# Gated causal cross-attention and block-quantised linear layer over 32 batches

A Trainium2 kernel in raw Bass, and a series of changes to it. Each change is traced through the code, then its result is given.

Each of the 36 steps runs sixteen slots, and five pipeline stages keep up to five batches in flight. In a slot TensorE computes one head's scores, transposes an earlier head's probabilities and runs some parts of the projection units listed in `UNITS`. These units share four PSUM banks, and `free_bank` makes each new owner wait for the owner four places earlier. ScalarE writes the rounded high halves and the exponentials, VectorE the low halves, row maxima, normalisation and residual sums, and GpSimd divides probabilities and rescales blocks, while the sync queue loads inputs, stacks q and k and stores outputs. Counting semaphores order the engines, and step 1 also transposes the five weights through buffers that later hold x tiles, values and probabilities.

## The inputs

The reference program's inputs, by name, type and shape:

~~~text
x: float32 [32, 256, 512]
ctx_1024: float32 [32, 256, 512]
g_xattn: float32 [1]
g_ffn: float32 [1]
L0_xattn_w_q: float32 [512, 512]
L0_xattn_b_q: float32 [512]
L0_xattn_w_k: float32 [512, 512]
L0_xattn_b_k: float32 [512]
L0_xattn_w_v: float32 [512, 512]
L0_xattn_b_v: float32 [512]
L0_xattn_w_o: float32 [512, 512]
L0_xattn_b_o: float32 [512]
L0_ffn_weight: float32 [512, 512]
L0_ffn_bias: float32 [512]
~~~

## The kernel

This version passes the check below.

~~~python
from contextlib import ExitStack
import concourse.bass as bass
from concourse import mybir
F32 = mybir.dt.float32
F32R = mybir.dt.float32r
BF16 = mybir.dt.bfloat16
F8 = mybir.dt.float8e4
ALU = mybir.AluOpType
ACT = mybir.ActivationFunctionType
AX = mybir.AxisListType
P = 128
HEADS = 16
LN_EPS = 1e-5
FP6_MAX = 7.5
SCALE_MIN = 1e-30
FP6_BLOCK = 32
MASKED = 1e37
GRID = 2.0 ** -6
TIE = 2.0 ** -20
SLOTS = HEADS
GROUP = 4
PT_LAG = 3
AV_HEADS = 2 * GROUP
AV_SLOT = 3
AV_STEPS = 3
UNITS = [("cT", 0, 1), ("cT", 1, 1), ("q", 1, 2), ("dT", 0, 4), ("k", 0, 1), ("dT", 1, 4), ("f", 0, 4), ("xT", 0, 1),
         ("f", 1, 4), ("xT", 1, 1), ("o", 0, 3), ("o", 1, 3), ("q", 0, 1), ("v", 0, 1), ("k", 1, 1), ("v", 1, 1)]
LAST_O = ((1, ("dT", 0)), (4, ("dT", 1)), (4, ("o", 0)), (5, ("o", 1)), (9, ("f", 0)), (10, ("f", 1)))
BANKS = 4
PARTS = {"cT": 1, "xT": 1, "dT": 1, "q": 4, "k": 4, "v": 4, "o": 4, "f": 4}
SLOT_PARTS = (2, 4, 4, 0, 2, 5, 4, 2, 3, 4, 3, 3, 3, 3, 2, 2)
WEIGHT_SLOTS = {"k": (1, (0, 0, 0, 0)), "q": (1, (0, 0, 0, 0)), "v": (1, (6, 9, 9, 9)), "o": (1, (10, 12, 12, 13)),
                "f": (1, (13, 14, 14, 14))}
BIAS_SLOT = 1
ADD_SLOT = 14
WSCALE_SLOT = 8
ROUND_SLOT = 11
STAGES = 5
XB_SLOTS = (9, 12)
LN1_SLOT = 6
XN_SLOTS = (2, 3)
X_RING = 5
P_RING = 4
def fused_kernel(nc, x, ctx_in, g_xattn, g_ffn, w_q, b_q, w_k, b_k, w_v, b_v, w_o, b_o, w_f, b_f, out):
    B, S, D = x.shape
    T = S // P
    KC = D // P
    DK = D // HEADS
    NB = D // FP6_BLOCK
    SCALE = -float(DK) ** -0.5
    STEPS = B + STAGES - 1
    WEIGHTS = "kqvof"
    w_dram = dict(zip(WEIGHTS, (w_k, w_q, w_v, w_o, w_f)))
    STACK_DMAS = 3 * GROUP // 2
    assert T == 2 and GROUP * DK == P and KC * GROUP == HEADS
    def live(b):
        return not isinstance(b, int) or 0 <= b < B
    usual = [(u, part) for u, (kind, _, _) in enumerate(UNITS) for part in range(PARTS[kind])]
    slot_of = [s for s in range(SLOTS) for _ in range(SLOT_PARTS[s])]
    assert len(usual) == len(slot_of)
    lag_of = {(kind, half): lag for kind, half, lag in UNITS}
    work = {}
    for i in range(STEPS):
        if i == B + 2:
            for s, (kind, half) in LAST_O:
                work.setdefault((i, s), []).extend((kind, half, i - lag_of[kind, half], p) for p in range(PARTS[kind]))
        else:
            for (u, part), s in zip(usual, slot_of):
                kind, half, lag = UNITS[u]
                if live(i - lag):
                    work.setdefault((i, s), []).append((kind, half, i - lag, part))
    taken = []
    for i in range(STEPS):
        for s in range(SLOTS):
            if s == AV_SLOT and live(i - AV_STEPS):
                taken += [("av", r, i - AV_STEPS) for r in range(2)]
            taken += [(kind, half, b) for kind, half, b, part in work.get((i, s), ()) if part == 0]
            if (i, s) == (1, ADD_SLOT):
                taken.append(("bias", 0, 0))
    place_of = {who: n for n, who in enumerate(taken)}
    def at(i, n):
        return isinstance(i, int) and i == n
    def some(n):
        return not isinstance(n, int) or n > 0
    with ExitStack() as es:
        def sb(name, shape, dt=F32):
            return es.enter_context(nc.sbuf_tensor(name, shape, dt))
        def pb(name):
            return es.enter_context(nc.psum_tensor(name, [P, 512], F32))
        def sem(name):
            return es.enter_context(nc.semaphore(name))
        w_hi = {n: sb(f"w{n}_hi", [P, KC, D], F32R) for n in WEIGHTS}
        w_lo = {n: sb(f"w{n}_lo", [P, KC, D], F32R) for n in WEIGHTS}
        ident = sb("ident", [P, P])
        causal = sb("causal", [P, 2 * P], BF16)
        minus_half = sb("minus_half", [P, T])
        gates = sb("gates", [P, 2])
        gate = sb("gate", [P, 2])
        bias_q = sb("bias_q", [P, KC])
        bias_k = sb("bias_k", [P, KC])
        bias_v = sb("bias_v", [P, KC])
        add_o = sb("add_o", [P, D])
        add_f = sb("add_f", [P, D])
        xs_yz = sb("xs_yz", [P, X_RING + 1, T, D])
        xs, yz = xs_yz[:, :X_RING], xs_yz[:, X_RING]
        cs = sb("cs", [P, T, D])
        xn = sb("xn", [P, T, D])
        aT_hi = sb("aT_hi", [P, KC, S], F32R)
        aT_lo = sb("aT_lo", [P, KC, S], F32R)
        cT_hi = sb("cT_hi", [P, KC, S], F32R)
        cT_lo = sb("cT_lo", [P, KC, S], F32R)
        q_hi = sb("q_hi", [P, 2, S], F32R)
        q_lo = sb("q_lo", [P, 2, S], F32R)
        k_hi = sb("k_hi", [P, 2, S], F32R)
        k_lo = sb("k_lo", [P, 2, S], F32R)
        q_stack = sb("q_stack", [3 * DK, HEADS, S], F32R)
        k_stack = sb("k_stack", [3 * DK, HEADS, S], F32R)
        vs = sb("vs", [P, 2, T, D])
        all_probs = sb("all_probs", [P, P_RING + HEADS, 3 * P])
        probs = all_probs[:, :P_RING, :]
        probsT = all_probs[:, P_RING:, :]
        neg_max = sb("neg_max", [P, 2, T, HEADS])
        den = sb("den", [P, 2, T, HEADS])
        rden = sb("rden", [P, 2, T, HEADS])
        oT_hi = sb("oT_hi", [P, KC, S], F32R)
        oT_lo = sb("oT_lo", [P, KC, S], F32R)
        y8 = sb("y8", [P, T, D], F8)
        stats1 = sb("stats1", [P, T, 6])
        mom1 = sb("mom1", [P, T, 2])
        var1 = sb("var1", [P, T])
        rstd1 = sb("rstd1", [P, T])
        stats2 = sb("stats2", [P, T, 6])
        mom2 = sb("mom2", [P, T, 2])
        var2 = sb("var2", [P, T])
        rstd2 = sb("rstd2", [P, T])
        amax = sb("amax", [P, T * NB])
        blk = sb("blk", [P, T * NB])
        blk_inv = sb("blk_inv", [P, T * NB])
        blk_up = sb("blk_up", [P, T * NB])
        free = all_probs[:, :, :].rearrange("p h k -> p (h k)")
        x_places = xs[:, 2:4].rearrange("p r t d -> p (r t) d")
        raw = {"k": vs[:, :, :, :].rearrange("p n t d -> p (n t) d"), "q": x_places,
               "v": free[:, :KC * D].rearrange("p (c d) -> p c d", c=KC),
               "o": x_places, "f": xs_yz[:, X_RING - 1:].rearrange("p r t d -> p (r t) d")}
        wf_rows = raw["f"].rearrange("p c d -> p (c d)")
        w8_rows = free[:, KC * D:KC * D + KC * D // 4].bitcast(F8)
        wmax, wblk, wblk_inv, wblk_up = (free[:, KC * D + KC * D // 4 + n * KC * NB:][:, :KC * NB] for n in range(4))
        weight_scale = {"q": SCALE, "k": 1.0, "v": 1.0, "o": gate[:, 0:1], "f": gate[:, 1:2]}
        proj = [pb(f"proj{n}") for n in range(BANKS)]
        s_ps = [pb(f"s_ps{n}") for n in range(2)]
        pT_ps = [pb(f"pT_ps{n}") for n in range(2)]
        weight_ps = s_ps + pT_ps
        consts = sem("consts")
        ident_ok = sem("ident_ok")
        small_in = sem("small_in")
        raw_in = {w: [sem(f"raw_{w}_in{n}") for n in range(2)] for w in WEIGHTS}
        added_in = sem("added_in")
        gate_ok = sem("gate_ok")
        wT_done = sem("wT_done")
        whi_ok = sem("whi_ok")
        wlo_ok = sem("wlo_ok")
        wscale_ok = sem("wscale_ok")
        wz_ok = sem("wz_ok")
        w8_ok = sem("w8_ok")
        wd_ok = sem("wd_ok")
        bv_hi_ok = sem("bv_hi_ok")
        bv_lo_ok = sem("bv_lo_ok")
        addo_done = sem("addo_done")
        add_ok = sem("add_ok")
        x_in = sem("x_in")
        c_in = sem("c_in")
        out_moved = sem("out_moved")
        stacked = {k: [[sem(f"{k}_stacked{n}_{e}") for e in range(2)] for n in range(2)] for k in "qk"}
        st1 = sem("st1")
        mo1 = sem("mo1")
        va1 = sem("va1")
        rs1 = sem("rs1")
        xn_ok = sem("xn_ok")
        xb_ok = sem("xb_ok")
        st2, mo2, va2, rs2 = sem("st2"), sem("mo2"), sem("va2"), sem("rs2")
        done = {k: sem(f"{k}_done") for k in ("xT", "cT", "dT", "q", "k", "v", "o", "f")}
        hi_ok = {k: sem(f"{k}_hi_ok") for k in ("xT", "cT", "dT", "q", "k", "oT")}
        left = {k: sem(f"{k}_left") for k in ("xT", "cT", "dT", "q", "k", "v", "o", "f")}
        s_done = sem("s_done")
        max_ok = sem("max_ok")
        p_ok = sem("p_ok")
        rden_ok = sem("rden_ok")
        div_ok = sem("div_ok")
        pT_done = sem("pT_done")
        pT_even = sem("pT_even")
        pT_odd = sem("pT_odd")
        av_done = sem("av_done")
        olo_ok = sem("olo_ok")
        y_ok = sem("y_ok")
        amax_ok = sem("amax_ok")
        blk_ok = sem("blk_ok")
        inv_ok = sem("inv_ok")
        z_ok = [sem(f"z_ok{t}") for t in range(T)]
        y8_ok = [sem(f"y8_ok{t}") for t in range(T)]
        xd_ok = sem("xd_ok")
        xf_ok = sem("xf_ok")
        def batch_of(t, b):
            return t[bass.ds(b, 1), :, :].rearrange("o (t p) d -> p (o t) d", p=P)
        def wide(a, n):
            return a.unsqueeze(2).to_broadcast([P, a.shape[1], n])
        def blocks(a):
            return a.rearrange("p (n w) -> p n w", w=FP6_BLOCK)
        def column(b):
            return b.rearrange("(c p) -> p c", p=P)
        def across(b):
            return b.partition_broadcast(P)
        def for_steps(step):
            for i in range(STEPS):
                step(i, i)
        def weight_chunks(i, slot):
            for n, w in enumerate(WEIGHTS):
                for c, its_slot in enumerate(WEIGHT_SLOTS[w][1]):
                    if at(i, WEIGHT_SLOTS[w][0]) and slot == its_slot:
                        yield KC * n + c, w, c
        def place(ph, lag):
            return (ph - lag) % X_RING
        def side(ph, lag):
            return (ph - lag) % 2
        def transposed_head(i, s):
            lag = 2 if s >= PT_LAG else 3
            return lag, i - lag, (s - PT_LAG) % SLOTS
        def finished(i, s, ago=1):
            n = SLOTS * i + s - ago
            for kind, half, b, part in work.get((n // SLOTS, n % SLOTS), ()):
                if part == PARTS[kind] - 1:
                    yield kind, half, b
        def bank_of(kind, half, b):
            return proj[place_of[kind, half, b] % BANKS]
        def bank_before(kind, half, b):
            n = place_of[kind, half, b] - BANKS
            return taken[n] if n >= 0 else None
        block = es.enter_context(nc.Block())
        @block.sync
        def _(sp):
            def load_weight(w):
                for n, arrived in enumerate(raw_in[w]):
                    cols = slice(n * D // 2, (n + 1) * D // 2)
                    sp.dma_start(raw[w][:, :, cols],
                                 w_dram[w][:, cols].rearrange("(c p) d -> p c d", p=P)).then_inc(arrived, 16)
            def load_first():
                load_weight("k")
                load_weight("q")
                for t, src in ((gates[:, 0:1], g_xattn), (gates[:, 1:2], g_ffn)):
                    sp.dma_start(t, across(src)).then_inc(small_in, 16)
                for t, src in ((bias_q, b_q), (bias_k, b_k), (bias_v, b_v)):
                    sp.dma_start(t[:, :], column(src), allow_slow_non_contiguous=True).then_inc(small_in, 16)
            def load_last():
                for n, arrived in enumerate(raw_in["f"]):
                    sp.dma_start(raw["f"][:, 2 * n:2 * n + 2, :],
                                 w_f[n * S:(n + 1) * S, :].rearrange("(c p) d -> p c d", p=P)).then_inc(arrived, 16)
                load_weight("v")
                for t, src in ((add_o, b_o), (add_f, b_f)):
                    sp.dma_start(t[:, :], across(src)).then_inc(added_in, 16)
                sp.wait_ge(wT_done, KC * (WEIGHTS.index("q") + 1))
                load_weight("o")
            def stack(kind, b, pair):
                dst, sources = (q_stack, (q_hi, q_lo, q_hi)) if kind == "q" else (k_stack, (k_hi, k_hi, k_lo))
                for j in range(GROUP):
                    for r, src in enumerate(sources):
                        h = 2 * GROUP * pair + j
                        sp.dma_start(dst[r * DK:(r + 1) * DK, h:h + GROUP + 1:GROUP, :].bitcast(F32),
                                     src[j * DK:(j + 1) * DK, :, :].bitcast(F32)).then_inc(
                                         stacked[kind][pair][j // 2], 16)
            def step(i, ph):
                if live(i - 2):
                    if some(n := HEADS * (i - 2)):
                        sp.wait_ge(max_ok, n)
                    sp.wait_ge(left["k"], 2 * (i - 2) + 2)
                    stack("k", i - 2, 1)
                if live(i):
                    if i == 1:
                        sp.wait_ge(xn_ok, 2)
                    elif 1 < i < X_RING:
                        sp.wait_ge(wT_done, KC * len(WEIGHTS))
                    elif i >= X_RING:
                        sp.wait_ge(out_moved, 16 * T * (i - X_RING + 1))
                    sp.dma_start(xs[:, place(ph, 0), :, :], batch_of(x, i)).then_inc(x_in, 16)
                    if some(n := 2 * i):
                        sp.wait_ge(done["cT"], n)
                    sp.dma_start(cs[:, :, :], batch_of(ctx_in, i)).then_inc(c_in, 16)
                if at(i, 0):
                    load_first()
                if at(i, 1):
                    load_last()
                if live(i - 2):
                    sp.wait_ge(left["q"], 2 * (i - 2) + 2)
                    stack("q", i - 2, 1)
                if live(i - 4):
                    for half in range(T):
                        sp.wait_ge(left["f"], 2 * (i - 4) + half + 1)
                        sp.dma_start(out[i - 4, half * P:(half + 1) * P, :], xs[:, place(ph, 4), half, :]).then_inc(
                            out_moved, 16)
                b = i - 1
                if live(b):
                    if some(b):
                        sp.wait_ge(max_ok, HEADS * (b - 1) + HEADS // 2)
                    else:
                        sp.wait_ge(left["k"], 2 * b + 1)
                    stack("k", b, 0)
                    sp.wait_ge(left["q"], 2 * b + 1)
                    stack("q", b, 0)
            for_steps(step)
            sp.wait_ge(out_moved, 16 * T * B)
        @block.gpsimd
        def _(pool):
            nc.gpsimd.memset(ident[:, :], 0.0).then_inc(consts, 1)
            nc.gpsimd.memset(causal[:, :], 0.0).then_inc(consts, 1)
            nc.gpsimd.memset(minus_half[:, :], -0.5).then_inc(consts, 1)
            pool.wait_ge(consts, 3)
            nc.gpsimd.affine_select(out=ident[:, :], in_=ident[:, :], compare_op=ALU.not_equal, fill=1.0, base=0,
                                    pattern=[[-1, P]], channel_multiplier=1).then_inc(ident_ok, 1)
            nc.gpsimd.affine_select(out=causal[:, P:], in_=causal[:, P:], compare_op=ALU.is_ge, fill=MASKED, base=0,
                                    pattern=[[-1, P]], channel_multiplier=1).then_inc(ident_ok, 1)
            def divide(b, h, sd):
                pool.wait_ge(rden_ok, HEADS * b + h + 1)
                for t, cols in enumerate((slice(0, P), slice(P, 3 * P))):
                    p = probs[:, h % P_RING, cols]
                    last = nc.gpsimd.tensor_tensor(p, p, rden[:, sd, t, h:h + 1].to_broadcast([P, (1 + t) * P]),
                                                   ALU.mult)
                last.then_inc(div_ok, 1)
            def deviation(b, t):
                pool.wait_ge(va2, 2 * b + t + 1)
                nc.gpsimd.tensor_tensor(rstd2[:, t:t + 1], var2[:, t:t + 1], minus_half[:, t:t + 1],
                                        ALU.pow).then_inc(rs2, 1)
            def scaled(b, t):
                pool.wait_ge(inv_ok, 2 * b + t + 1)
                nc.gpsimd.tensor_tensor(blocks(yz[:, t, :]), blocks(yz[:, t, :]),
                                        wide(blk_inv[:, t * NB:(t + 1) * NB], FP6_BLOCK),
                                        ALU.mult).then_inc(z_ok[t], 1)
            def dequantised(b, t):
                pool.wait_ge(ident_ok, 2)
                pool.wait_ge(y8_ok[t], b + 1)
                nc.gpsimd.tensor_tensor(blocks(yz[:, t, :]), blocks(y8[:, t, :]),
                                        wide(blk_up[:, t * NB:(t + 1) * NB], FP6_BLOCK),
                                        ALU.mult).then_inc(xd_ok, 1)
            def with_bias(b, t):
                pool.wait_ge(y_ok, 2 * b + t + 1)
                x1 = xs[:, b % X_RING, t, :]
                nc.gpsimd.tensor_tensor(x1, x1, add_f[:, :], ALU.add).then_inc(xf_ok, 1)
            def step(i, ph):
                if at(i, 1):
                    pool.wait_ge(wscale_ok, 4)
                    nc.gpsimd.tensor_tensor(blocks(wf_rows), blocks(wf_rows), wide(wblk_inv, FP6_BLOCK),
                                            ALU.mult).then_inc(wz_ok, 1)
                    pool.wait_ge(w8_ok, 1)
                    nc.gpsimd.tensor_tensor(blocks(wf_rows), blocks(w8_rows), wide(wblk_up, FP6_BLOCK),
                                            ALU.mult).then_inc(wd_ok, 1)
                for s in range(SLOTS):
                    lag, h = (2, s - 1) if s else (3, SLOTS - 1)
                    if live(i - lag):
                        divide(i - lag, h, side(ph, lag))
                    b = i - 1
                    if at(i, 1) and s == XB_SLOTS[0]:
                        pool.wait_ge(add_ok, 2)
                    if s in XB_SLOTS and live(b):
                        pool.wait_ge(xn_ok, 2 * b + 2)
                        xb = xs[:, place(ph, 1), XB_SLOTS.index(s), :]
                        nc.gpsimd.tensor_tensor(xb, xb, add_o[:, :], ALU.add).then_inc(xb_ok, 1)
                    if s == LN1_SLOT + 1 and live(i):
                        pool.wait_ge(va1, i + 1)
                        nc.gpsimd.tensor_tensor(rstd1[:, :], var1[:, :], minus_half[:, :], ALU.pow).then_inc(rs1, 1)
                    for ago, stage in ((1, deviation), (4, scaled), (7, dequantised), (9, with_bias)):
                        for kind, half, of in finished(i, s, ago):
                            if kind == "o":
                                stage(of, half)
            for_steps(step)
        @block.tensor
        def _(pe):
            pe.wait_ge(ident_ok, 1)
            def three(out, a_hi, a_lo, b_hi, b_lo, chunks=range(KC)):
                for c in chunks:
                    nc.tensor.matmul(out, a_hi(c), b_hi(c), start=c == 0, stop=False)
                    nc.tensor.matmul(out, a_hi(c), b_lo(c), start=False, stop=False)
                    last = nc.tensor.matmul(out, a_lo(c), b_hi(c), start=False, stop=c == KC - 1)
                return last
            def free_bank(kind, half, b):
                before = bank_before(kind, half, b)
                if before and before[0] == "av":
                    pe.wait_ge(olo_ok, 2 * before[2] + before[1] + 1)
                elif before and before[0] == "bias":
                    pe.wait_ge(add_ok, 1)
                elif before:
                    pe.wait_ge(left[before[0]], 2 * before[2] + before[1] + 1)
            def transpose_weight(u, w, c):
                if w == "f" and c == 0:
                    pe.wait_ge(wd_ok, 1)
                elif w != "f" and c % 2 == 0:
                    pe.wait_ge(raw_in[w][c // 2], 16)
                if u >= len(weight_ps):
                    pe.wait_ge(wlo_ok, u - len(weight_ps) + 1)
                for m in range(KC):
                    last = nc.tensor.transpose(weight_ps[u % len(weight_ps)][:, m * P:(m + 1) * P],
                                               raw[w][:, m, c * P:(c + 1) * P], ident[:, :])
                last.then_inc(wT_done, 1)
            def bias_through_o():
                pe.wait_ge(bv_lo_ok, 1)
                pe.wait_ge(wlo_ok, KC * (WEIGHTS.index("o") + 1))
                free_bank("bias", 0, 0)
                three(bank_of("bias", 0, 0)[:, :], lambda c: oT_hi[:, c, 0:P], lambda c: oT_lo[:, c, 0:P],
                      lambda c: w_hi["o"][:, c, :], lambda c: w_lo["o"][:, c, :]).then_inc(addo_done, 1)
            def scores(b, h):
                n = HEADS * b + h
                bank = s_ps[h % 2]
                if h % 8 in (0, 2):
                    pe.wait_ge(stacked["q"][h // 8][h % 8 // 2], STACK_DMAS * 16 * (b + 1))
                    pe.wait_ge(stacked["k"][h // 8][h % 8 // 2], STACK_DMAS * 16 * (b + 1))
                if some(n - 1):
                    pe.wait_ge(max_ok, n - 1)
                nc.tensor.matmul(bank[:, P:3 * P], q_stack[:, h, P:S], k_stack[:, h, :], start=True, stop=True)
                nc.tensor.matmul(bank[:, 0:P], q_stack[:, h, 0:P], k_stack[:, h, 0:P], start=True,
                                 stop=True).then_inc(s_done, 1)
            def transpose_probs(b, h):
                pe.wait_ge(div_ok, HEADS * b + h + 1)
                if some(n := 8 * b + h // 2):
                    pe.wait_ge(pT_odd if h % 2 else pT_even, n)
                for m in range(3):
                    last = nc.tensor.transpose(pT_ps[h % 2][:, m * P:(m + 1) * P],
                                               probs[:, h % P_RING, m * P:(m + 1) * P], ident[:, :])
                last.then_inc(pT_done, 1)
            def weigh_values(b, sd):
                pe.wait_ge(pT_even, 8 * b + 8)
                pe.wait_ge(pT_odd, 8 * b + 8)
                pe.wait_ge(left["v"], 2 * b + 2)
                for r in range(2):
                    free_bank("av", r, b)
                    bank = bank_of("av", r, b)
                    for half in range(2):
                        for kt in range(T):
                            for j in range(GROUP):
                                h = AV_HEADS * r + GROUP * half + j
                                last = nc.tensor.matmul(
                                    bank[j * DK:(j + 1) * DK, half * S + kt * P:(half + 1) * S],
                                    vs[:, sd, kt, h * DK:(h + 1) * DK],
                                    probsT[:, h, 2 * P * kt:2 * P + P * kt], start=kt == 0,
                                    stop=kt == T - 1, tile_position=(0, j * DK))
                    last.then_inc(av_done, 1)
            def unit(kind, half, b, part):
                bank = bank_of(kind, half, b)
                if part == 0:
                    free_bank(kind, half, b)
                if part == 0 and at(b, 0) and kind in WEIGHTS:
                    pe.wait_ge(wlo_ok, KC * (WEIGHTS.index(kind) + 1))
                tok = slice(half * P, (half + 1) * P)
                if kind in ("xT", "cT", "dT"):
                    src = {"xT": xn, "cT": cs, "dT": yz}[kind]
                    if kind == "xT":
                        pe.wait_ge(xn_ok, 2 * b + half + 1)
                    elif kind == "cT":
                        pe.wait_ge(c_in, 16 * (b + 1))
                    else:
                        pe.wait_ge(xd_ok, 2 * b + half + 1)
                    for c in range(KC):
                        last = nc.tensor.transpose(bank[:, c * P:(c + 1) * P], src[:, half, c * P:(c + 1) * P],
                                                   ident[:, :])
                elif kind in ("q", "k"):
                    m = part // 2
                    hi, lo, src = (aT_hi, aT_lo, "xT") if kind == "q" else (cT_hi, cT_lo, "cT")
                    if part == 0:
                        pe.wait_ge(left[src], 2 * b + 2)
                    cols = slice((2 * half + m) * P, (2 * half + m + 1) * P)
                    last = three(bank[:, m * S:(m + 1) * S],
                                 lambda c: w_hi[kind][:, c, cols], lambda c: w_lo[kind][:, c, cols],
                                 lambda c: hi[:, c, :], lambda c: lo[:, c, :],
                                 range(part % 2 * KC // 2, (part % 2 + 1) * KC // 2))
                else:
                    hi, lo, src = {"v": (cT_hi, cT_lo, "cT"), "o": (oT_hi, oT_lo, None),
                                   "f": (aT_hi, aT_lo, "dT")}[kind]
                    if part == 0 and kind == "o":
                        pe.wait_ge(olo_ok, 2 * b + 2)
                    elif part == 0:
                        pe.wait_ge(left[src], 2 * b + half + 1)
                    last = three(bank[:, :], lambda c: hi[:, c, tok], lambda c: lo[:, c, tok],
                                 lambda c: w_hi[kind][:, c, :], lambda c: w_lo[kind][:, c, :], (part,))
                if part == PARTS[kind] - 1:
                    last.then_inc(done[kind], 1)
            def step(i, ph):
                if at(i, 2):
                    pe.wait_ge(wlo_ok, len(WEIGHTS) * KC)
                    pe.wait_ge(add_ok, 1)
                for s in range(SLOTS):
                    if live(i - 2):
                        scores(i - 2, s)
                    if s == AV_SLOT and live(i - AV_STEPS):
                        weigh_values(i - AV_STEPS, side(ph, AV_STEPS))
                    lag, b, h = transposed_head(i, s)
                    if live(b):
                        transpose_probs(b, h)
                    for kind, half, of, part in work.get((i, s), ()):
                        unit(kind, half, of, part)
                    for chunk in weight_chunks(i, s):
                        transpose_weight(*chunk)
                    if at(i, 1) and s == ADD_SLOT:
                        bias_through_o()
            for_steps(step)
        @block.scalar
        def _(act):
            def weight_hi(u, w, c):
                act.wait_ge(wT_done, u + 1)
                nc.scalar.activation(w_hi[w][:, c, :], weight_ps[u % len(weight_ps)][:, :], ACT.Copy,
                                     scale=weight_scale[w]).then_inc(whi_ok, 1)
            def gates_and_biases():
                act.wait_ge(small_in, 16 * 5)
                nc.scalar.activation(gate[:, :], gates[:, :], ACT.Tanh).then_inc(gate_ok, 1)
                nc.scalar.activation(bias_q[:, :], bias_q[:, :], ACT.Copy, scale=SCALE).then_inc(gate_ok, 1)
                nc.scalar.activation(oT_hi[:, :, 0:P], wide(bias_v[:, :], P), ACT.Copy).then_inc(bv_hi_ok, 1)
                act.wait_ge(gate_ok, 2)
            def exponentials(b, h, sd):
                n = HEADS * b + h
                act.wait_ge(max_ok, n + 1)
                for t, cols in enumerate((slice(0, P), slice(P, 3 * P))):
                    last = nc.scalar.activation(probs[:, h % P_RING, cols], probs[:, h % P_RING, cols], ACT.Exp,
                                                scale=-1.0, bias=neg_max[:, sd, t, h:h + 1],
                                                accum_out=den[:, sd, t, h:h + 1])
                last.then_inc(p_ok, 1)
            def unit(kind, half, b):
                bank = bank_of(kind, half, b)
                if kind in ("o", "f"):
                    return
                act.wait_ge(done[kind], 2 * b + half + 1)
                if kind == "v":
                    if some(n := 2 * (b - 1)):
                        act.wait_ge(av_done, n)
                    nc.scalar.activation(vs[:, side(b, 0), half, :], bank[:, :], ACT.Copy).then_inc(left["v"], 1)
                elif kind in ("q", "k"):
                    if some(n := b + half):
                        for e in range(2):
                            act.wait_ge(stacked[kind][1 - half][e], STACK_DMAS * 16 * n)
                    dst, bias = (q_hi, bias_q) if kind == "q" else (k_hi, bias_k)
                    for m in range(2):
                        last = nc.scalar.activation(dst[:, m, :], bank[:, m * S:(m + 1) * S], ACT.Identity,
                                                    bias=bias[:, 2 * half + m:2 * half + m + 1])
                    last.then_inc(hi_ok[kind], 1)
                else:
                    dst = cT_hi if kind == "cT" else aT_hi
                    if kind == "cT":
                        if some(n := 2 * b):
                            act.wait_ge(done["k"], n)
                            act.wait_ge(done["v"], n)
                    elif kind == "xT":
                        if some(n := 2 * (b - 3) + half + 1):
                            act.wait_ge(done["f"], n)
                    else:
                        act.wait_ge(done["q"], 2 * (min(b + 2, B - 1) if isinstance(b, int) else b + 2) + 2)
                    nc.scalar.activation(dst[:, :, half * P:(half + 1) * P],
                                         bank[:, :].rearrange("p (c k) -> p c k", c=KC),
                                         ACT.Copy).then_inc(hi_ok[kind], 1)
            def to_grid(b, t):
                act.wait_ge(gate_ok, 2)
                act.wait_ge(z_ok[t], b + 1)
                nc.scalar.activation(y8[:, t, :], yz[:, t, :], ACT.Copy, scale=GRID, bias=-TIE * GRID,
                                     saturate=False).then_inc(y8_ok[t], 1)
            def output_hi(b, r):
                act.wait_ge(av_done, 2 * b + r + 1)
                if some(n := 2 * b):
                    act.wait_ge(done["o"], n)
                nc.scalar.activation(oT_hi[:, 2 * r:2 * r + 2, :].rearrange("p m s -> p (m s)"),
                                     bank_of("av", r, b)[:, :],
                                     ACT.Copy).then_inc(hi_ok["oT"], 1)
            def step(i, ph):
                for s in range(SLOTS):
                    for kind, half, of in finished(i, s):
                        unit(kind, half, of)
                    if s == AV_SLOT + 1 and live(i - AV_STEPS):
                        for r in range(2):
                            output_hi(i - AV_STEPS, r)
                    if live(i - 2):
                        exponentials(i - 2, s, side(ph, 2))
                    lag, b, h = transposed_head(i, s)
                    if live(b) and h % 2:
                        act.wait_ge(pT_done, HEADS * b + h + 1)
                        if some(b):
                            act.wait_ge(av_done, 2 * (b - 1) + h // AV_HEADS + 1)
                        nc.scalar.activation(probsT[:, h, :], pT_ps[1][:, 0:3 * P],
                                             ACT.Copy).then_inc(pT_odd, 1)
                    for chunk in weight_chunks(i, s - 1):
                        weight_hi(*chunk)
                    if at(i, 1) and s == BIAS_SLOT:
                        gates_and_biases()
                    if at(i, 1) and s == ROUND_SLOT:
                        act.wait_ge(wz_ok, 1)
                        nc.scalar.activation(w8_rows, wf_rows, ACT.Copy, scale=GRID, bias=-TIE * GRID,
                                             saturate=False).then_inc(w8_ok, 1)
                    for kind, half, of in finished(i, s, 6):
                        if kind == "o":
                            to_grid(of, half)
            for_steps(step)
        @block.vector
        def _(dve):
            def weight_lo(u, w, c):
                dve.wait_ge(whi_ok, u + 1)
                nc.vector.scalar_tensor_tensor(w_lo[w][:, c, :], weight_ps[u % len(weight_ps)][:, :], weight_scale[w],
                                               w_hi[w][:, c, :].bitcast(F32), ALU.mult,
                                               ALU.subtract).then_inc(wlo_ok, 1)
            def weight_scales():
                for arrived in raw_in["f"]:
                    dve.wait_ge(arrived, 16)
                nc.vector.tensor_reduce(wmax, blocks(wf_rows), AX.X, ALU.max,
                                        apply_absolute_value=True).then_inc(wscale_ok, 1)
                dve.wait_ge(wscale_ok, 1)
                nc.vector.tensor_scalar(wblk, wmax, 1.0 / FP6_MAX, SCALE_MIN, ALU.mult,
                                        ALU.max).then_inc(wscale_ok, 1)
                dve.wait_ge(wscale_ok, 2)
                nc.vector.reciprocal(wblk_inv, wblk).then_inc(wscale_ok, 1)
                nc.vector.tensor_scalar(wblk_up, wblk, 1.0 / GRID, None, ALU.mult).then_inc(wscale_ok, 1)
            def added():
                dve.wait_ge(added_in, 16 * 2)
                dve.wait_ge(addo_done, 1)
                nc.vector.scalar_tensor_tensor(add_o[:, :], add_o[:, :], gate[:, 0:1], bank_of("bias", 0, 0)[:, :], ALU.mult,
                                               ALU.add).then_inc(add_ok, 1)
                nc.vector.tensor_scalar(add_f[:, :], add_f[:, :], gate[:, 1:2], None, ALU.mult).then_inc(add_ok, 1)
            def bias_v_lo():
                dve.wait_ge(bv_hi_ok, 1)
                nc.vector.tensor_tensor(oT_lo[:, :, 0:P], wide(bias_v[:, :], P), oT_hi[:, :, 0:P].bitcast(F32),
                                        ALU.subtract).then_inc(bv_lo_ok, 1)
                dve.wait_ge(gate_ok, 2)
            def maxima(b, h, sd):
                n = HEADS * b + h
                if some(n - P_RING + 1):
                    dve.wait_ge(pT_done, n - P_RING + 1)
                dve.compute_val(n + 1)
                dve.wait_ge(ident_ok, 2)
                dve.wait_ge(s_done, n + 1)
                for t, cols in enumerate((slice(0, P), slice(P, 3 * P))):
                    last = nc.vector.tensor_tensor_reduce(
                        probs[:, h % P_RING, cols], s_ps[h % 2][:, cols], causal[:, (1 - t) * P:], 1.0, MASKED,
                        ALU.add, ALU.min, neg_max[:, sd, t, h:h + 1])
                last.then_inc(max_ok, 1)
            def moments(n, tiles, src, stats, mom, var, st, mo, va):
                for t in tiles:
                    last = nc.vector.bn_stats(stats[:, t, :], src[:, t, :])
                last.then_inc(st, 1)
                dve.wait_ge(ident_ok, 2)
                dve.wait_ge(st, n)
                for t in tiles:
                    last = nc.vector.bn_aggr(mom[:, t, :], stats[:, t, :])
                last.then_inc(mo, 1)
                dve.wait_ge(mo, n)
                nc.vector.tensor_scalar(var[:, tiles[0]:tiles[-1] + 1], mom[:, tiles[0]:tiles[-1] + 1, 1], LN_EPS, None,
                                        ALU.add).then_inc(va, 1)
            def unit(kind, half, b):
                bank = bank_of(kind, half, b)
                x1 = xs[:, b % X_RING]
                if kind in ("q", "k"):
                    dve.wait_ge(hi_ok[kind], 2 * b + half + 1)
                    hi, lo, bias = (q_hi, q_lo, bias_q) if kind == "q" else (k_hi, k_lo, bias_k)
                    for m in range(2):
                        last = nc.vector.scalar_tensor_tensor(
                            lo[:, m, :], bank[:, m * S:(m + 1) * S], bias[:, 2 * half + m:2 * half + m + 1],
                            hi[:, m, :].bitcast(F32), ALU.add, ALU.subtract)
                    last.then_inc(left[kind], 1)
                elif kind == "o":
                    dve.wait_ge(done["o"], 2 * b + half + 1)
                    dve.wait_ge(xb_ok, 2 * b + half + 1)
                    nc.vector.tensor_tensor(x1[:, half, :], bank[:, :], x1[:, half, :], ALU.add).then_inc(left["o"], 1)
                    dve.wait_ge(left["o"], 2 * b + half + 1)
                    moments(2 * b + half + 1, (half,), x1, stats2, mom2, var2, st2, mo2, va2)
                elif kind == "f":
                    dve.wait_ge(done["f"], 2 * b + half + 1)
                    dve.wait_ge(xf_ok, 2 * b + half + 1)
                    nc.vector.tensor_tensor(x1[:, half, :], bank[:, :], x1[:, half, :], ALU.add).then_inc(left["f"], 1)
                elif kind != "v":
                    dve.wait_ge(hi_ok[kind], 2 * b + half + 1)
                    hi, lo = (cT_hi, cT_lo) if kind == "cT" else (aT_hi, aT_lo)
                    tok = slice(half * P, (half + 1) * P)
                    nc.vector.tensor_tensor(lo[:, :, tok], bank[:, :].rearrange("p (c k) -> p c k", c=KC),
                                            hi[:, :, tok].bitcast(F32), ALU.subtract).then_inc(left[kind], 1)
            def reciprocals(b, h, sd):
                dve.wait_ge(p_ok, HEADS * b + h + 1)
                nc.vector.reciprocal(rden[:, sd, :, h], den[:, sd, :, h]).then_inc(rden_ok, 1)
            def output_lo(b, r):
                dve.wait_ge(hi_ok["oT"], 2 * b + r + 1)
                nc.vector.tensor_tensor(oT_lo[:, 2 * r:2 * r + 2, :].rearrange("p m s -> p (m s)"),
                                        bank_of("av", r, b)[:, :],
                                        oT_hi[:, 2 * r:2 * r + 2, :].rearrange("p m s -> p (m s)").bitcast(F32),
                                        ALU.subtract).then_inc(olo_ok, 1)
            def normalise(b, t):
                dve.wait_ge(rs2, 2 * b + t + 1)
                if some(b):
                    dve.wait_ge(done["dT"], 2 * b + t - 1)
                nc.vector.tensor_scalar(yz[:, t, :], xs[:, b % X_RING, t, :], mom2[:, t, 0:1], rstd2[:, t:t + 1],
                                        ALU.subtract, ALU.mult).then_inc(y_ok, 1)
            def block_maxima(b, t):
                dve.wait_ge(y_ok, 2 * b + t + 1)
                nc.vector.tensor_reduce(amax[:, t * NB:(t + 1) * NB], blocks(yz[:, t, :]), AX.X,
                                        ALU.max, apply_absolute_value=True).then_inc(amax_ok, 1)
            def scales(b, t):
                own = slice(t * NB, (t + 1) * NB)
                dve.wait_ge(amax_ok, 2 * b + t + 1)
                nc.vector.tensor_scalar(blk[:, own], amax[:, own], 1.0 / FP6_MAX, SCALE_MIN, ALU.mult,
                                        ALU.max).then_inc(blk_ok, 1)
                dve.wait_ge(blk_ok, 2 * b + t + 1)
                nc.vector.reciprocal(blk_inv[:, own], blk[:, own])
                nc.vector.tensor_scalar(blk_up[:, own], blk[:, own], 1.0 / GRID, None,
                                        ALU.mult).then_inc(inv_ok, 1)
            def normal_rows(b, t):
                dve.wait_ge(rs1, b + 1)
                if some(n := 2 * b):
                    dve.wait_ge(done["xT"], n)
                nc.vector.tensor_scalar(xn[:, t, :], xs[:, b % X_RING, t, :], mom1[:, t, 0:1], rstd1[:, t:t + 1],
                                        ALU.subtract, ALU.mult).then_inc(xn_ok, 1)
            def step(i, ph):
                for s in range(SLOTS):
                    if live(i - 2):
                        maxima(i - 2, s, side(ph, 2))
                    lag, h = (2, s - 1) if s else (3, SLOTS - 1)
                    if live(i - lag):
                        reciprocals(i - lag, h, side(ph, lag))
                    if s in XN_SLOTS and i > 1 and live(i - 1):
                        normal_rows(i - 1, XN_SLOTS.index(s))
                    lag, b, h = transposed_head(i, s)
                    if live(b) and h % 2 == 0:
                        dve.wait_ge(pT_done, HEADS * b + h + 1)
                        if some(b):
                            dve.wait_ge(av_done, 2 * (b - 1) + h // AV_HEADS + 1)
                        nc.vector.tensor_copy(probsT[:, h, :], pT_ps[0][:, 0:3 * P]).then_inc(pT_even, 1)
                    for ago, stage in ((4, scales), (3, block_maxima), (2, normalise)):
                        for kind, half, of in finished(i, s, ago):
                            if kind == "o":
                                stage(of, half)
                    for kind, half, of in finished(i, s):
                        unit(kind, half, of)
                    if s == AV_SLOT + 1 and live(i - AV_STEPS):
                        for r in range(2):
                            output_lo(i - AV_STEPS, r)
                    for chunk in weight_chunks(i, s - 1):
                        weight_lo(*chunk)
                    if at(i, 1) and s == ADD_SLOT - 1:
                        bias_v_lo()
                    if at(i, 1) and s == WSCALE_SLOT:
                        weight_scales()
                    if at(i, 1) and s == ADD_SLOT + 1:
                        added()
                    if s == LN1_SLOT and live(i):
                        dve.wait_ge(x_in, 16 * (i + 1))
                        moments(i + 1, (0, 1), xs[:, place(ph, 0)], stats1, mom1, var1, st1, mo1, va1)
                    if i == 0 and s == SLOTS - 1:
                        for t in range(T):
                            normal_rows(0, t)
            for_steps(step)
_INS = ["x", "ctx_1024", "g_xattn", "g_ffn", "L0_xattn_w_q", "L0_xattn_b_q", "L0_xattn_w_k", "L0_xattn_b_k",
        "L0_xattn_w_v", "L0_xattn_b_v", "L0_xattn_w_o", "L0_xattn_b_o", "L0_ffn_weight", "L0_ffn_bias"]
def kernel(**inputs):
    import numpy as _np
    import concourse.bacc as _bacc
    from concourse import mybir as _mybir
    from concourse.bass_utils import run_bass_kernel_spmd as _run
    nc = _bacc.Bacc("TRN2", target_bir_lowering=False, num_devices=1, dynamic_dma_scratch_size=1024)
    arrays, args = {}, []
    for name in _INS:
        a = _np.ascontiguousarray(inputs[name])
        arrays[f"in_{name}"] = a
        args.append(nc.dram_tensor(f"in_{name}", a.shape, _mybir.dt.from_np(a.dtype), kind="ExternalInput").ap())
    out = nc.dram_tensor("out", inputs["x"].shape, F32, kind="ExternalOutput").ap()
    fused_kernel(nc, *args, out)
    r = _run(nc, [arrays], core_ids=[0])
    return r.results[0]["out"]
~~~

## The check

Each version is built for the chip and then run in the instruction-level simulator with its race detector on. The run must end, and the outputs must be finite and agree with the reference within bounds. A version can fail by a data race (a PSUM bank conflict among them), a semaphore race, a deadlock, NaN or inf, wrong values, a read of memory that it has not written, or a refusal by the build. The simulator fills memory that was never written with NaN and refuses most reads of bytes that still belong to an earlier tile.

## Change 1, to the kernel above

~~~diff
--- before.py
+++ after.py
@@ -28,7 +28,7 @@
 LAST_O = ((1, ("dT", 0)), (4, ("dT", 1)), (4, ("o", 0)), (5, ("o", 1)), (9, ("f", 0)), (10, ("f", 1)))
 BANKS = 4
 PARTS = {"cT": 1, "xT": 1, "dT": 1, "q": 4, "k": 4, "v": 4, "o": 4, "f": 4}
-SLOT_PARTS = (2, 4, 4, 0, 2, 5, 4, 2, 3, 4, 3, 3, 3, 3, 2, 2)
+SLOT_PARTS = (2, 4, 4, 1, 1, 5, 4, 2, 3, 4, 4, 1, 3, 3, 3, 2)
 WEIGHT_SLOTS = {"k": (1, (0, 0, 0, 0)), "q": (1, (0, 0, 0, 0)), "v": (1, (6, 9, 9, 9)), "o": (1, (10, 12, 12, 13)),
                 "f": (1, (13, 14, 14, 14))}
 BIAS_SLOT = 1
@@ -211,7 +211,7 @@
             return b.partition_broadcast(P)
         def for_steps(step):
             for i in range(STEPS):
-                step(i, i)
+                step(i, i % X_RING)
         def weight_chunks(i, slot):
             for n, w in enumerate(WEIGHTS):
                 for c, its_slot in enumerate(WEIGHT_SLOTS[w][1]):
@@ -268,8 +268,6 @@
                                          stacked[kind][pair][j // 2], 16)
             def step(i, ph):
                 if live(i - 2):
-                    if some(n := HEADS * (i - 2)):
-                        sp.wait_ge(max_ok, n)
                     sp.wait_ge(left["k"], 2 * (i - 2) + 2)
                     stack("k", i - 2, 1)
                 if live(i):
~~~

The change redistributes SLOT_PARTS, passes i % X_RING instead of i as ph, and drops the sync engine's max_ok wait before stack("k", i - 2, 1). Two things are to be checked: whether side(ph, lag) names the same half of vs, den and rden for writer and reader at every step, and whether left["k"] alone orders those DMAs after the previous batch's last reads of k_stack.

ACT stores values at `vs[:, side(b, 0), half, :]`, so batch 2 lies in half 0 and batch 3 in half 1. `weigh_values` reads at `side(ph, AV_STEPS)`. Batch 2 is weighed in step 5, where `ph` is 0 and `(0 - 3) % 2` is 1. In slot 2 of that step `("dT", 0)` has already waited for `left["v"]` at 8, so half 1 holds batch 3's values. Head 15 misses too: `exponentials` put its sums at `side(4, 2)` = 0, and `reciprocals` reads `side(0, 3)` = 1. The parity is wrong whenever `i // 5` is odd, so batches 2 to 6, 12 to 16 and 22 to 26 use another batch's values.

The second k unit now ends in slot 14. DVE raises `left["k"]` in slot 15, after `maxima` there has waited for head 15's `s_done`. The Trainium skill, "TensorE: Matmul & The Clock Gate", says that matmuls complete in program order, so all the previous batch's reads of `k_stack` are over and this place holds. The outputs are wrong through the first place alone.

Verdict: it gives wrong values.

Result: the version gave wrong values.

~~~text
output 0 (32, 256, 512): relative error 3.695e-01 (under 2e-2 is asked for); farthest at (22, 161, 29): -2.044818878173828 for 2.9046342372894287
~~~

## Change 2, to the kernel above

~~~diff
--- before.py
+++ after.py
@@ -28,7 +28,7 @@
 LAST_O = ((1, ("dT", 0)), (4, ("dT", 1)), (4, ("o", 0)), (5, ("o", 1)), (9, ("f", 0)), (10, ("f", 1)))
 BANKS = 4
 PARTS = {"cT": 1, "xT": 1, "dT": 1, "q": 4, "k": 4, "v": 4, "o": 4, "f": 4}
-SLOT_PARTS = (2, 4, 4, 0, 2, 5, 4, 2, 3, 4, 3, 3, 3, 3, 2, 2)
+SLOT_PARTS = (2, 4, 4, 1, 1, 5, 4, 2, 3, 4, 4, 1, 3, 3, 3, 2)
 WEIGHT_SLOTS = {"k": (1, (0, 0, 0, 0)), "q": (1, (0, 0, 0, 0)), "v": (1, (6, 9, 9, 9)), "o": (1, (10, 12, 12, 13)),
                 "f": (1, (13, 14, 14, 14))}
 BIAS_SLOT = 1
~~~

The change redistributes the 46 unit parts over the sixteen slots in SLOT_PARTS, so that some q, k and v parts run in other slots. Two things are to be checked: whether every unit's free_bank wait still covers the last reader of its proj bank, and whether step 1 stays free of a circular wait among the second k unit, bias_through_o, weight_lo and added.

`place_of` numbers the owners in the order in which the PE loop takes them, and `free_bank` waits for the owner four places earlier. `left` is raised by a bank's last reader: ACT for v, DVE for every other kind. A full step takes 18 places. Every owner is emptied at least one slot before its bank is taken again, as with `("dT", 1)` in slot 4 after `("dT", 0)`, emptied in slot 3; `("f", 0)` in slot 5 after `("k", 0)`, emptied in slot 4; and `("dT", 0)` in slot 2 after `("v", 1)`, emptied in slot 0. Each wait covers its bank and looks back to work that does not need the waiter.

In step 1 the second k unit ends in slot 14, so ACT and DVE empty it in slot 15. `bias_through_o`, in slot 14, waits for `bv_lo_ok` 1 (DVE slot 13), `wlo_ok` 16 (`weight_lo` 15, DVE slot 14) and, as place 9 after place 5, `left["q"]` 1 (DVE slot 11). None of these lies in slot 15. There DVE empties k, runs `weight_lo` 17 to 19, and then `added` finds `addo_done`. No circle closes.

Verdict: it passes the check.

Result: the version passed the check.

## Change 3, on top of change 2

~~~diff
--- before.py
+++ after.py
@@ -21,8 +21,8 @@
 GROUP = 4
 PT_LAG = 3
 AV_HEADS = 2 * GROUP
-AV_SLOT = 3
-AV_STEPS = 3
+AV_SLOTS = (11, 3)
+AV_STEPS = (2, 3)
 UNITS = [("cT", 0, 1), ("cT", 1, 1), ("q", 1, 2), ("dT", 0, 4), ("k", 0, 1), ("dT", 1, 4), ("f", 0, 4), ("xT", 0, 1),
          ("f", 1, 4), ("xT", 1, 1), ("o", 0, 3), ("o", 1, 3), ("q", 0, 1), ("v", 0, 1), ("k", 1, 1), ("v", 1, 1)]
 LAST_O = ((1, ("dT", 0)), (4, ("dT", 1)), (4, ("o", 0)), (5, ("o", 1)), (9, ("f", 0)), (10, ("f", 1)))
@@ -72,8 +72,7 @@
     taken = []
     for i in range(STEPS):
         for s in range(SLOTS):
-            if s == AV_SLOT and live(i - AV_STEPS):
-                taken += [("av", r, i - AV_STEPS) for r in range(2)]
+            taken += [("av", r, i - AV_STEPS[r]) for r in range(2) if s == AV_SLOTS[r] and live(i - AV_STEPS[r])]
             taken += [(kind, half, b) for kind, half, b, part in work.get((i, s), ()) if part == 0]
             if (i, s) == (1, ADD_SLOT):
                 taken.append(("bias", 0, 0))
@@ -422,23 +421,22 @@
                     last = nc.tensor.transpose(pT_ps[h % 2][:, m * P:(m + 1) * P],
                                                probs[:, h % P_RING, m * P:(m + 1) * P], ident[:, :])
                 last.then_inc(pT_done, 1)
-            def weigh_values(b, sd):
-                pe.wait_ge(pT_even, 8 * b + 8)
-                pe.wait_ge(pT_odd, 8 * b + 8)
+            def weigh_values(b, r, sd):
+                pe.wait_ge(pT_even, 8 * b + 4 * r + 4)
+                pe.wait_ge(pT_odd, 8 * b + 4 * r + 4)
                 pe.wait_ge(left["v"], 2 * b + 2)
-                for r in range(2):
-                    free_bank("av", r, b)
-                    bank = bank_of("av", r, b)
-                    for half in range(2):
-                        for kt in range(T):
-                            for j in range(GROUP):
-                                h = AV_HEADS * r + GROUP * half + j
-                                last = nc.tensor.matmul(
-                                    bank[j * DK:(j + 1) * DK, half * S + kt * P:(half + 1) * S],
-                                    vs[:, sd, kt, h * DK:(h + 1) * DK],
-                                    probsT[:, h, 2 * P * kt:2 * P + P * kt], start=kt == 0,
-                                    stop=kt == T - 1, tile_position=(0, j * DK))
-                    last.then_inc(av_done, 1)
+                free_bank("av", r, b)
+                bank = bank_of("av", r, b)
+                for half in range(2):
+                    for kt in range(T):
+                        for j in range(GROUP):
+                            d = (AV_HEADS * r + GROUP * half + j) * DK
+                            last = nc.tensor.matmul(
+                                bank[j * DK:(j + 1) * DK, half * S + kt * P:(half + 1) * S],
+                                vs[:, sd, kt, d:d + DK],
+                                probsT[:, GROUP * half + j, 2 * P * kt:2 * P + P * kt], start=kt == 0,
+                                stop=kt == T - 1, tile_position=(0, j * DK))
+                last.then_inc(av_done, 1)
             def unit(kind, half, b, part):
                 bank = bank_of(kind, half, b)
                 if part == 0:
@@ -485,8 +483,9 @@
                 for s in range(SLOTS):
                     if live(i - 2):
                         scores(i - 2, s)
-                    if s == AV_SLOT and live(i - AV_STEPS):
-                        weigh_values(i - AV_STEPS, side(ph, AV_STEPS))
+                    for r in range(2):
+                        if s == AV_SLOTS[r] and live(i - AV_STEPS[r]):
+                            weigh_values(i - AV_STEPS[r], r, side(ph, AV_STEPS[r]))
                     lag, b, h = transposed_head(i, s)
                     if live(b):
                         transpose_probs(b, h)
@@ -565,17 +564,17 @@
                 for s in range(SLOTS):
                     for kind, half, of in finished(i, s):
                         unit(kind, half, of)
-                    if s == AV_SLOT + 1 and live(i - AV_STEPS):
-                        for r in range(2):
-                            output_hi(i - AV_STEPS, r)
+                    for r in range(2):
+                        if s == AV_SLOTS[r] + 1 and live(i - AV_STEPS[r]):
+                            output_hi(i - AV_STEPS[r], r)
                     if live(i - 2):
                         exponentials(i - 2, s, side(ph, 2))
                     lag, b, h = transposed_head(i, s)
                     if live(b) and h % 2:
                         act.wait_ge(pT_done, HEADS * b + h + 1)
-                        if some(b):
-                            act.wait_ge(av_done, 2 * (b - 1) + h // AV_HEADS + 1)
-                        nc.scalar.activation(probsT[:, h, :], pT_ps[1][:, 0:3 * P],
+                        if some(n := 2 * b + h // AV_HEADS):
+                            act.wait_ge(av_done, n)
+                        nc.scalar.activation(probsT[:, h % AV_HEADS, :], pT_ps[1][:, 0:3 * P],
                                              ACT.Copy).then_inc(pT_odd, 1)
                     for chunk in weight_chunks(i, s - 1):
                         weight_hi(*chunk)
@@ -715,18 +714,18 @@
                     lag, b, h = transposed_head(i, s)
                     if live(b) and h % 2 == 0:
                         dve.wait_ge(pT_done, HEADS * b + h + 1)
-                        if some(b):
-                            dve.wait_ge(av_done, 2 * (b - 1) + h // AV_HEADS + 1)
-                        nc.vector.tensor_copy(probsT[:, h, :], pT_ps[0][:, 0:3 * P]).then_inc(pT_even, 1)
+                        if some(n := 2 * b + h // AV_HEADS):
+                            dve.wait_ge(av_done, n)
+                        nc.vector.tensor_copy(probsT[:, h % AV_HEADS, :], pT_ps[0][:, 0:3 * P]).then_inc(pT_even, 1)
                     for ago, stage in ((4, scales), (3, block_maxima), (2, normalise)):
                         for kind, half, of in finished(i, s, ago):
                             if kind == "o":
                                 stage(of, half)
                     for kind, half, of in finished(i, s):
                         unit(kind, half, of)
-                    if s == AV_SLOT + 1 and live(i - AV_STEPS):
-                        for r in range(2):
-                            output_lo(i - AV_STEPS, r)
+                    for r in range(2):
+                        if s == AV_SLOTS[r] + 1 and live(i - AV_STEPS[r]):
+                            output_lo(i - AV_STEPS[r], r)
                     for chunk in weight_chunks(i, s - 1):
                         weight_lo(*chunk)
                     if at(i, 1) and s == ADD_SLOT - 1:
~~~

The change splits weigh_values into two calls, at slot 11 and at slot 3 of the next step, and folds probsT onto eight head places. Two things are to be checked: whether the av_done waits keep each probsT place until weigh_values has read its earlier head, and whether output_hi and output_lo write oT_hi and oT_lo only after the previous batch's o units have read them.

Head h of batch b is transposed in slot h + 3 of step b + 2, heads 13 to 15 in slots 0 to 2 of the next step. `av_done` reaches 2b + 1 after heads 0 to 7 (slot 11) and 2b + 2 after heads 8 to 15 (slot 3). Head 8 reuses head 0's place, and its copy waits for `2 * b + h // AV_HEADS` = 2b + 1. Head 0 of batch b waits for 2b, which is r = 1 of batch b - 1. By the Trainium skill, "TensorE: Matmul & The Clock Gate", the last matmul's increment follows all earlier ones. In both slots PE issues `weigh_values` before the transpose, and its `pT_even` and `pT_odd` waits count copies of earlier slots only. Every place is kept, without a circle.

`output_hi` runs in slot 12 for r = 0 and in slot 4 for r = 1. Both wait for `done["o"]` at 2b, both o units of batch b - 1, which run in slots 7 to 9 of step b + 2. `output_lo` waits for `hi_ok["oT"]` and so follows. For b = 0 the earlier readers are `bias_v_lo` and `bias_through_o`; the latter waits for `bv_lo_ok` and precedes the first av matmul on PE. `taken` moves the av places to the slots where PE takes them, so `free_bank` still follows the order of use.

Verdict: it passes the check.

Result: the version passed the check.

## Change 4, on top of change 3

~~~diff
--- before.py
+++ after.py
@@ -115,7 +115,7 @@
         q_stack = sb("q_stack", [3 * DK, HEADS, S], F32R)
         k_stack = sb("k_stack", [3 * DK, HEADS, S], F32R)
         vs = sb("vs", [P, 2, T, D])
-        all_probs = sb("all_probs", [P, P_RING + HEADS, 3 * P])
+        all_probs = sb("all_probs", [P, P_RING + AV_HEADS, 3 * P])
         probs = all_probs[:, :P_RING, :]
         probsT = all_probs[:, P_RING:, :]
         neg_max = sb("neg_max", [P, 2, T, HEADS])
@@ -267,8 +267,6 @@
                                          stacked[kind][pair][j // 2], 16)
             def step(i, ph):
                 if live(i - 2):
-                    if some(n := HEADS * (i - 2)):
-                        sp.wait_ge(max_ok, n)
                     sp.wait_ge(left["k"], 2 * (i - 2) + 2)
                     stack("k", i - 2, 1)
                 if live(i):
~~~

The change shrinks all_probs to P_RING + AV_HEADS places and removes the sync engine's max_ok wait before stack("k", i - 2, 1). Two things are to be checked: whether left["k"] reaches its awaited value only after scores has finished reading heads 8 to 15 of the previous batch from k_stack, and whether every view through probsT and free lies inside the smaller all_probs.

In step i - 1 the second k unit of batch i - 2 has three parts in slot 13 and its last in slot 14, so DVE raises `left["k"]` to 2(i - 2) + 2 in slot 15. Earlier in that slot's body `maxima(i - 2, s, side(ph, 2))` handles head 15 of batch i - 3 and waits for its `s_done`. That increment sits on the second matmul of `scores`, and the Trainium skill, "TensorE: Matmul & The Clock Gate", says that matmuls complete in program order. Once `left["k"]` is reached, heads 8 to 15 have been read from `k_stack` and `q_stack`, so both pair 1 stacks may overwrite them. At i = 2 no earlier batch exists.

`all_probs` now has 12 places of 384 floats, 4608 in all. `probsT` keeps 8 places, and its indices are `h % AV_HEADS` and `GROUP * half + j`, at most 7. In `free`, `raw["v"]` takes floats 0 to 2047, `w8_rows` 2048 to 2559, and the four scale views 64 each up to 2815. All lie inside.

Verdict: it passes the check.

Result: the version passed the check.

## Change 5, on top of change 3

~~~diff
--- before.py
+++ after.py
@@ -28,7 +28,7 @@
 LAST_O = ((1, ("dT", 0)), (4, ("dT", 1)), (4, ("o", 0)), (5, ("o", 1)), (9, ("f", 0)), (10, ("f", 1)))
 BANKS = 4
 PARTS = {"cT": 1, "xT": 1, "dT": 1, "q": 4, "k": 4, "v": 4, "o": 4, "f": 4}
-SLOT_PARTS = (2, 4, 4, 1, 1, 5, 4, 2, 3, 4, 4, 1, 3, 3, 3, 2)
+SLOT_PARTS = (2, 4, 4, 0, 2, 5, 4, 2, 3, 4, 3, 3, 3, 3, 2, 2)
 WEIGHT_SLOTS = {"k": (1, (0, 0, 0, 0)), "q": (1, (0, 0, 0, 0)), "v": (1, (6, 9, 9, 9)), "o": (1, (10, 12, 12, 13)),
                 "f": (1, (13, 14, 14, 14))}
 BIAS_SLOT = 1
@@ -115,7 +115,7 @@
         q_stack = sb("q_stack", [3 * DK, HEADS, S], F32R)
         k_stack = sb("k_stack", [3 * DK, HEADS, S], F32R)
         vs = sb("vs", [P, 2, T, D])
-        all_probs = sb("all_probs", [P, P_RING + HEADS, 3 * P])
+        all_probs = sb("all_probs", [P, P_RING + AV_HEADS, 3 * P])
         probs = all_probs[:, :P_RING, :]
         probsT = all_probs[:, P_RING:, :]
         neg_max = sb("neg_max", [P, 2, T, HEADS])
~~~

The change sets SLOT_PARTS to another distribution of the same 46 parts and shrinks all_probs to P_RING + AV_HEADS places. Two things are to be checked: whether the proj banks taken around AV_SLOTS, where a q unit now spans slots 10 and 11, are each released before reuse without a circular wait, and whether all accesses through probsT and free stay inside all_probs.

With this list `("q", 0)` has three parts in slot 10 and its last in slot 11, behind `weigh_values` for r = 0. The places there run q, av, v, k, v, so q and av lie in neighbouring banks and neither clears the other. Four places back, q follows `("f", 1)`, emptied in slot 7; av follows `("xT", 1)`, slot 8; `("v", 0)` follows `("o", 0)`, slot 9; `("v", 1)`, in slot 14, follows q, emptied in slot 12. Around slot 3, `("k", 0)` ends in slot 4 and is emptied in slot 5, where `("xT", 0)` takes its bank. PE issues slot 5's scores and transposes before its units, and of PE's slot 5 the emptying by ACT and DVE needs only those, so the wait is met. `("f", 1)` in slot 6 follows av r = 1, emptied in slot 4. No circle closes.

`all_probs` has 12 × 384 = 4608 floats. `probsT` indices `h % AV_HEADS` and `GROUP * half + j` stop at 7, within its eight places. The views of `free` end at 2048 + 512 + 4 × 64 = 2816. Every access stays inside.

Verdict: it passes the check.

Result: the version passed the check.
